# A change to a kernel

A Trainium2 kernel in raw Bass. Each change is traced through the code before it is run; then its result is given, and at the end why.

## The inputs

From the reference program:

~~~python
kernel_name = 'mk_dlrm_tower_d1_rec_r8_5c25bf'
~~~

The reference program's inputs, by name, type and shape:

~~~text
dense_ctx: float32 [1024, 16]
ids: int32 [1024, 39]
tbl_0: float32 [12500, 16]
tbl_1: float32 [1250, 16]
tbl_2: float32 [1000, 16]
tbl_3: float32 [12500, 16]
tbl_4: float32 [12500, 16]
tbl_5: float32 [12500, 16]
tbl_6: float32 [125000, 16]
tbl_7: float32 [125000, 16]
tbl_8: float32 [125000, 16]
tbl_9: float32 [125000, 16]
tbl_10: float32 [1250, 16]
tbl_11: float32 [125000, 16]
tbl_12: float32 [1000, 16]
tbl_13: float32 [1000, 16]
tbl_14: float32 [125000, 16]
tbl_15: float32 [1000, 16]
tbl_16: float32 [1250, 16]
tbl_17: float32 [125000, 16]
tbl_18: float32 [12500, 16]
tbl_19: float32 [12500, 16]
tbl_20: float32 [1000, 16]
tbl_21: float32 [1000, 16]
tbl_22: float32 [125000, 16]
tbl_23: float32 [1250, 16]
tbl_24: float32 [1000, 16]
tbl_25: float32 [1250, 16]
tbl_26: float32 [1250, 16]
tbl_27: float32 [125000, 16]
tbl_28: float32 [12500, 16]
tbl_29: float32 [1250, 16]
tbl_30: float32 [125000, 16]
tbl_31: float32 [1000, 16]
tbl_32: float32 [12500, 16]
tbl_33: float32 [1000, 16]
tbl_34: float32 [1000, 16]
tbl_35: float32 [12500, 16]
tbl_36: float32 [125000, 16]
tbl_37: float32 [1250, 16]
tbl_38: float32 [1250, 16]
W_top1: float32 [400, 512]
b_top1: float32 [512]
W_top2: float32 [512, 256]
b_top2: float32 [256]
W_top3: float32 [256, 1]
L0_rec_f0: float32 [1521, 128]
L0_rec_f1: float32 [4992, 128]
L0_rec_f2: float32 [4992, 128]
~~~

## The kernel

This version passes the check below. Parts that the changes do not touch are left out, as marked.

~~~python
from contextlib import ExitStack
import numpy as np
import concourse.bass as bass
from concourse import mybir
F32 = mybir.dt.float32
F32R = mybir.dt.float32r
U32 = mybir.dt.uint32
ALU = mybir.AluOpType
ACT = mybir.ActivationFunctionType
AX_X = mybir.AxisListType.X
P = 128
B, F, D, G = 1024, 39, 16, 128
H1, H2 = 512, 256
DENSE = 16
TB = P // D
TILES = 4
GCOLS = TILES * P
BATCH = P
GROUPS = BATCH * D // GCOLS
STEPS = GROUPS * TILES
NBATCH = B // BATCH
NGROUP = GROUPS * NBATCH
SHIFTS = F // 2 + 1
SPT = P // F
KT = -(-SHIFTS // SPT)
KR = SPT * F
FX = F + 1
CYCLIC = KR + KT - 1
FB = 4
BANKS = -(-F // FB)
RING = 5
ACT_BANKS = (0, 3, 5, 7)
NA = len(ACT_BANKS)
DVE_BANKS = tuple(q for q in range(BANKS) if q not in ACT_BANKS)
MACS = sum(min(FB, F - FB * q) for q in DVE_BANKS)
CHAINS = 2
TERMS = NA * FB
W1_CHUNKS = 3
S3_BANK, X1_BANK, MISC_BANK = 5, 6, 7
SPLIT = (0, 1, 2)
NS = len(SPLIT)
CIN1_ORDER = (0, 1, 3, 4, 5, 6, 2)
FIRST_AT, FIRST_BANK = (0, 0), 4
PRODUCTS = ((0, 1), (0, 3), (0, 5), (0, 7), (0, 9), (1, 1), (1, 3))
SCALARS = (1, 0)
S3_AT = 5
HIGHS = ((0, 2), (0, 4), (0, 7))
POOL_LOWS = {0: (0, 1), 1: (2,)}
# ... lines 49 to 51 left out
L1_BANKS = ((6, 0, 1, 2), (3, 4, 0, 1))
L2_BANKS = ((6, 2), (3, 4))
L3_BANKS = (5, 2)
GATHERED, SUMMED = 8, 10
TURNS = ((9, 7), (10, 0), (10, 4), (10, 8))
TREE = (8, 4, 2)
def layout_constants():
    mask = (np.arange(P)[:, None] // D == np.arange(TB)[None, :]).astype(np.float32)
    return mask, np.eye(P, dtype=np.float32)
def pair_rows():
    k, i, f = np.ogrid[:KT, :SPT, :F]
    g, h = (f - KT * i) % F, (f + k) % F
    apart = KT * i + k + 0 * f
    return g * F + h, h * F + g, apart
def cin_tower(nc, dense_ctx, ids, tables, w_top1, b_top1, w_top2, b_top2, w_top3,
              w0_pair, w0_mirror, f1, f2, c_mask, c_eye, out):
    with ExitStack() as ctx:
        def sb(name, shape, dt=F32):
            return ctx.enter_context(nc.sbuf_tensor(name, shape, dt))
        def sem(name):
            return ctx.enter_context(nc.semaphore(name))
        w1_high = sb("w1_high", [P, F * G], F32R)
        w1_low = sb("w1_low", [P, F * G], F32R)
        w2 = sb("w2", [P, F, G])
        w0 = sb("w0", [KR, KT, G])
        w0_high = sb("w0_high", [KR, NS, G], F32R)
        w0_low = sb("w0_low", [KR, NS, G], F32R)
        mask = sb("mask", [P, TB])
        eye = sb("eye", [P, P])
        ids_now = sb("ids_now", [P, F], U32)
        x0_in = sb("x0_in", [P, F, D])
        x0_cols = sb("x0_cols", [CYCLIC, BATCH * D])
        x0_first = sb("x0_first", [KR, 2, GCOLS])
        prods = sb("prods", [P, KT, GCOLS])
# ... lines 86 to 89 left out
        x0_scal = sb("x0_scal", [P, 2, TILES, F])
        x0_diag = sb("x0_diag", [P, 2, TILES, TB, FX])
# ... lines 92 to 97 left out
        wt1 = sb("wt1", [P, 3, H1])
        wt1_dense = sb("wt1_dense", [DENSE, H1])
        wt2 = sb("wt2", [P, H1 // P, H2])
        wt3 = sb("wt3", [P, H2 // P])
        bt1 = sb("bt1", [P, H1 // P])
        bt2 = sb("bt2", [P, H2 // P])
# ... lines 104 to 111 left out
        ps = ctx.enter_context(nc.psum_tensor("ps", [P, 8, 512], F32))
        s_ids = sem("ids_loaded")
        s_const = sem("constants_loaded")
        s_w1 = [sem(f"w1_loaded{c}") for c in range(W1_CHUNKS)]
        s_w0 = sem("w0_loaded")
        s_w2 = sem("w2_loaded")
        s_top = sem("mlp_weights_loaded")
        s_gather = sem("rows_gathered")
        s_ones = sem("x0_diag_cleared")
        s_zero = sem("x0_diag_zeroed")
        s_fps = sem("first_factor_in_psum")
        s_w1h = sem("w1_high_ready")
        s_w1l = sem("w1_low_ready")
        s_w0s = sem("w0_folded")
        s_w0h = sem("w0_high_ready")
        s_w0l = sem("w0_low_ready")
        s_turn = sem("x0_transposed")
        s_cols = sem("x0_cols_stored")
        s_cyc = sem("x0_cols_repeated")
        s_first = [sem(f"first_factor_moved{i}") for i in range(2)]
        s_second = [sem(f"second_factor_moved{k}") for k in range(1, KT)]
        s_prod = sem("products_ready")
# ... lines 134 to 140 left out
        s_scal = sem("scalars_stored")
# ... lines 142 to 146 left out
        s_diag = [sem(f"x0_diag_moved{i}") for i in range(2)]
# ... lines 148 to 161 left out
        POOL_PARTS = [i for parts in POOL_LOWS.values() for i in parts]
        def low_ready(gf, i):
            return s_plow, (gf - 1) * len(POOL_PARTS) + POOL_PARTS.index(i) + 1
# ... lines 165 to 168 left out
        def banks_before(kind, n):
            t, q = divmod(n, BANKS)
            return t * len(kind) + sum(1 for k in kind if k < q)
# ... lines 172 to 184 left out
        block = ctx.enter_context(nc.Block())
        @block.sync
        def _(sp):
            sp.dma_start(ids_now[:, :], ids[0:BATCH, :].bitcast(U32)).then_inc(s_ids, 16)
            sp.dma_start(w0_a.rearrange("r (k m) -> r k m", m=G), w0_pair.rearrange("k r m -> r k m")) \
                .then_inc(s_w0, 16)
            sp.dma_start(w0_b.rearrange("r (k m) -> r k m", m=G), w0_mirror.rearrange("k r m -> r k m")) \
# ... lines 192 to 194 left out
            for c in range(W1_CHUNKS):
                sp.dma_start(w1_raw[:, c * n * G:(c + 1) * n * G].rearrange("p (f m) -> p f m", m=G),
                             f1_v[:, c * n:(c + 1) * n, :]).then_inc(s_w1[c], 16)
            sp.dma_start(w2[:, :, :], f2.rearrange("(f g) m -> g f m", g=G)).then_inc(s_w2, 16)
            def load_ids(bt):
                sp.wait_ge(s_gather, bt * (16 * F))
                sp.dma_start(ids_now[:, :], ids[bass.ds(bt * BATCH, BATCH), :].bitcast(U32)) \
                    .then_inc(s_ids, 16)
            def repeat(cols, n):
                for i in range(1, SPT + 1):
                    rows = min(F, CYCLIC - i * F)
                    sp.dma_start(x0_cols[i * F:i * F + rows, cols], x0_cols[0:rows, cols]).then_inc(s_cyc, 16)
                sp.wait_ge(s_cyc, n * (16 * SPT))
            def move_first(j):
                at = j % GROUPS * GCOLS
                for i in range(SPT):
                    row = -KT * i % F
                    sp.dma_start(x0_first[i * F:(i + 1) * F, j % 2, :], x0_cols[row:row + F, at:at + GCOLS]) \
                        .then_inc(s_first[j % 2], 16)
            def move_diag(gf, j):
                sp.wait_ge(s_scal, gf + 1)
                sp.wait_ge(s_s3, gf * TILES - TILES + CREDIT_S3)
                for b in range(TB):
                    rows = slice(b * D, (b + 1) * D)
                    sp.dma_start(x0_diag[rows, j % 2, :, b, 0:F], x0_scal[rows, j % 2, :, :]) \
                        .then_inc(s_diag[j % 2], 16)
            def move(gf, j):
                if j > 0:
                    sp.wait_ge(s_x1, gf)
                if j % GROUPS == 0:
                    move_first(j)
                at = j % GROUPS * GCOLS
                for k in range(1, KT):
                    sp.dma_start(prods[0:KR, k, :], x0_cols[k:k + KR, at:at + GCOLS]).then_inc(s_second[k - 1], 16)
                if j == 0:
                    sp.wait_ge(s_cols, 4)
                    repeat(slice(GCOLS, BATCH * D), 2)
                if j % GROUPS < GROUPS - 1:
                    move_first(j + 1)
            load_ids(1)
            sp.wait_ge(s_cols, 1)
            repeat(slice(0, GCOLS), 1)
            move(0, 0)
            sp.wait_ge(s_ones, 1)
            sp.wait_ge(s_scal, 1)
            for b in range(TB):
                rows = slice(b * D, (b + 1) * D)
                sp.dma_start(x0_diag[rows, 0, :, b, 0:F], x0_scal[rows, 0, :, :]).then_inc(s_diag[0], 16)
            with sp.Fori(0, NBATCH - 2) as bt:
                for j in range(1, GROUPS):
                    move(bt * GROUPS + j, j)
                    move_diag(bt * GROUPS + j, j)
                load_ids(bt + 2)
                sp.wait_ge(s_cols, bt * 4 + 8)
                repeat(slice(0, BATCH * D), bt + 3)
                move(bt * GROUPS + GROUPS, GROUPS)
                move_diag(bt * GROUPS + GROUPS, GROUPS)
            for gf in range((NBATCH - 2) * GROUPS + 1, NGROUP):
                if gf % GROUPS == 0:
                    sp.wait_ge(s_cols, 4 * NBATCH)
                    repeat(slice(0, BATCH * D), NBATCH + 1)
                move(gf, gf % GROUPS or GROUPS)
                move_diag(gf, gf % GROUPS or GROUPS)
            for h in range(2):
                sp.wait_ge(s_oute, h + 1)
                sp.dma_start(out.rearrange("b o -> o b")[:, h * 512:(h + 1) * 512],
                             y_row[:, h * 512:(h + 1) * 512]).then_inc(s_done, 16)
            sp.wait_ge(s_done, 32)
        @block.gpsimd
        def _(pool):
            pool.sem_inc(s_x2, CREDIT_X2)
            def gather(f):
                pool.indirect_dma_start(
                    out=x0_in[:, f, :], out_offset=None, in_=tables[f],
                    in_offset=bass.IndirectOffsetOnAxis(ap=ids_now[:, f:f + 1], axis=0),
                ).then_inc(s_gather, 16)
            def prologue():
                pool.wait_ge(s_ids, 16)
                for f in range(F):
                    gather(f)
            def add_up(bt, u, front=True):
                gf = bt * GROUPS + u // TILES + 1
                if front:
                    for i in POOL_LOWS.get(u % TILES, ()):
                        split_low(pool, gf, i)
                t = terms[:, u % 2]
                pool.wait_ge(s_ya, bt * (STEPS * NA) + NA * (u + 1) + CREDIT_A)
                pool.wait_ge(s_mac, bt * (STEPS * MACS) + MACS * (u + 1) + CREDIT_MAC)
                for i, n in enumerate(TREE):
                    if i:
                        pool.wait_ge(s_tree, bt * (STEPS * len(TREE)) + len(TREE) * u + i)
                    nc.gpsimd.tensor_tensor(t[:, 0:n], t[:, 0:n], t[:, n:2 * n], ALU.add).then_inc(s_tree, 1)
                pool.wait_ge(s_tree, bt * (STEPS * len(TREE)) + len(TREE) * (u + 1))
                pool.wait_ge(s_s3, bt * STEPS + u - 1 + CREDIT_S3)
                nc.gpsimd.tensor_tensor(x2[:, u % 2], t[:, 0], t[:, 1], ALU.add).then_inc(s_x2, 1)
            def share(done, n, steps):
                left = F - done
                return range(done + left * n // steps, done + left * (n + 1) // steps)
            prologue()
            pool.wait_ge(s_ids, 2 * 16)
            pool.wait_ge(s_turn, 4)
            ahead = 12
            for f in range(ahead):
                gather(f)
            for u in range(SUMMED):
                if u < GATHERED:
                    for f in share(ahead, u, GATHERED):
                        gather(f)
                add_up(0, u)
            with pool.Fori(0, NBATCH - 2) as bt:
                pool.wait_ge(s_ids, (bt + 3) * 16)
                pool.wait_ge(s_turn, bt * 4 + 8)
                add_up(bt, SUMMED)
                for n in range(1, STEPS):
                    if n <= GATHERED + STEPS - SUMMED:
                        for f in share(0, n - 1, GATHERED + STEPS - SUMMED):
                            gather(f)
                    add_up(bt, SUMMED + n)
            for u in range(SUMMED, 2 * STEPS):
                add_up(NBATCH - 2, u, u < 2 * STEPS - TILES)
        @block.tensor
        def _(pe):
            pe.sem_inc(s_s3, CREDIT_S3)
            def may_turn(bt, r):
                if r == 0:
                    pe.wait_ge(s_gather, bt * (16 * F) + 2 * (16 * F))
                    pe.wait_ge(s_scal, bt * GROUPS + GROUPS)
                else:
                    pe.wait_ge(s_cols, (bt + 1) * 4 + r)
            def turn(r, bank):
                for i in range(4):
                    mm = nc.tensor.transpose(ps[0:F, bank, i * P:(i + 1) * P],
                                             x0_in[:, :, 4 * r + i], eye[:, :])
                mm.then_inc(s_turn, 1)
            def turn_scalars(gf, j):
                pe.wait_ge(s_const, 16 * 2)
                pe.wait_ge(s_scal, gf)
                if j == GROUPS:
                    pe.wait_ge(s_cols, gf + 4)
                for t in range(TILES):
                    at = (j % GROUPS * TILES + t) * P
                    mm = nc.tensor.transpose(ps[:, MISC_BANK, t * F:(t + 1) * F],
                                             x0_cols[0:F, at:at + P], eye[0:F, 0:F])
                mm.then_inc(s_st, 1)
            def cin1(gf, k, first=False):
                order = range(KT) if first else CIN1_ORDER
                if k == order[0] and not first:
                    pe.wait_ge(s_prod, (gf + 1) * KT)
                if k in SPLIT and not first:
                    i = SPLIT.index(k)
                    pe.wait_ge(*low_ready(gf, i))
                    passes = ((w0_high[:, i, :], prods_high[:, i, :]), (w0_low[:, i, :], prods_high[:, i, :]),
                              (w0_high[:, i, :], prods_low[:, i, :]))
                else:
                    if first:
                        pe.wait_ge(s_prod, k + 1)
                    passes = ((w0[:, k, :], prods[0:KR, k, :]),)
                for n, (w, x) in enumerate(passes):
                    mm = nc.tensor.matmul(ps[:, X1_BANK, :], w, x, start=(k == order[0] and n == 0),
                                          stop=(k == order[-1] and n == len(passes) - 1))
                if k == order[-1]:
                    mm.then_inc(s_x1, 1)
            def cin2(bt, u, q, turn_next):
                n = BANKS * u + q
                old = n - RING
                if old % BANKS in ACT_BANKS:
                    pe.wait_ge(s_ya, bt * (STEPS * NA) + banks_before(ACT_BANKS, old + 1) + CREDIT_A)
                else:
                    pe.wait_ge(s_mac, bt * (STEPS * MACS) + macs_before(old + 1) + CREDIT_MAC)
                if u % TILES == 0 and q == 0:
                    pe.wait_ge(s_x1h, bt * GROUPS + u // TILES + 1)
                    pe.wait_ge(s_x1l, bt * GROUPS + u // TILES + 1)
                par, at = u // TILES % 2, u % TILES * P
                width = min(FB, F - FB * q) * G
                y = ps[:, n % RING, 0:width]
                high = w1_high[:, q * FB * G:q * FB * G + width]
                low = w1_low[:, q * FB * G:q * FB * G + width]
                nc.tensor.matmul(y, x1_high[:, par, at:at + P], high, start=True, stop=False)
                nc.tensor.matmul(y, x1_high[:, par, at:at + P], low, start=False, stop=False)
                if turn_next:
                    may_turn(bt, TURNS.index((u, q)))
                nc.tensor.matmul(y, x1_low[:, par, at:at + P], high, start=False, stop=True) \
                    .then_inc(s_y, 1)
            def sum_s3(bt, u):
                pe.wait_ge(s_x2, bt * STEPS + u - 1 + CREDIT_X2)
                j, t = divmod(u - 2, TILES)
                if t == 0:
                    pe.wait_ge(s_diag[j % 2], (bt * (GROUPS // 2) + j // 2 + 1) * (16 * TB))
                pe.wait_ge(s_s3e, bt * STEPS + u - 2 + CREDIT_S3E)
                nc.tensor.matmul(ps[:, S3_BANK, 0:TB * FX], x2[:, u % 2, :],
                                 x0_diag[:, j % 2, t].rearrange("p b f -> p (b f)"),
                                 start=True, stop=True).then_inc(s_s3, 1)
            def cin3(bt, lo, hi, scalars=NGROUP):
                if lo == 0:
                    pe.wait_ge(s_s3e, bt * STEPS + STEPS + CREDIT_S3E)
                    pe.wait_ge(s_scal, scalars)
                for f in range(lo, hi):
                    mm = nc.tensor.matmul(ps[:, MISC_BANK, 0:BATCH], w2[:, f, :], s3[:, f, :],
                                          start=(f == 0), stop=(f == F - 1))
                if hi == F:
                    mm.then_inc(s_l3, 1)
            def prologue():
                pe.wait_ge(s_const, 16 * 2)
                pe.wait_ge(s_top, 16 * 7)
                for c in range(NBATCH // 4):
                    for i in range(4):
                        mm = nc.tensor.transpose(ps[0:DENSE, c, i * P:(i + 1) * P],
                                                 dense_rows[:, 4 * c + i, :], eye[:, :])
                    mm.then_inc(s_den, 1)
                pe.wait_ge(s_dene, NBATCH // 4)
                pe.wait_ge(s_gather, 16 * F)
                for r in range(4):
                    turn(r, r)
                pe.wait_ge(s_cols, 1)
                turn_scalars(0, 0)
                pe.wait_ge(s_w0s, 1)
                for k in range(KT):
                    cin1(0, k, True)
                pe.wait_ge(s_w0h, NS)
                pe.wait_ge(s_w0l, NS)
                pe.wait_ge(s_w1h, W1_CHUNKS)
                pe.wait_ge(s_w1l, W1_CHUNKS)
                pe.wait_ge(s_cols, 4)
                pe.wait_ge(s_w2, 16)
            def step(bt, u, last):
                tile, j = u % TILES, u // TILES + 1
                front = not (last and j == GROUPS)
                gf = bt * GROUPS + j
                for q in range(BANKS):
                    turns = not last and (u, q) in TURNS
                    if (tile, q) == SCALARS and j == 2:
                        pe.wait_ge(s_r, bt * 2 + CREDIT_R)
                    cin2(bt, u, q, turns)
                    if q == S3_AT and u >= 2:
                        sum_s3(bt, u)
                    if turns:
                        turn(TURNS.index((u, q)), MISC_BANK)
                    if front and (tile, q) == SCALARS:
                        turn_scalars(gf, j)
                    if front and (tile, q) in CIN1:
                        n = CIN1.index((tile, q))
                        if n == KT - 1 and j == GROUPS - 1 and not last:
                            pe.wait_ge(s_cols, bt * 4 + 8)
                        cin1(gf, CIN1_ORDER[n])
                    if u == STEPS + 1 and q in CIN3:
                        part = CIN3.index(q)
                        cin3(bt, F * part // len(CIN3), F * (part + 1) // len(CIN3), gf + 1)
            def layer1(h):
                cols = slice(h * 512, (h + 1) * 512)
                terms1 = [(wt1_dense, dense_t)] + [(wt1[:, k, :], x) for k, x in enumerate((r1, r2, r3))]
                for c, bank in enumerate(L1_BANKS[h]):
                    if h == 0 and bank < RING:
                        pe.wait_ge(s_ya, NBATCH * STEPS * NA + CREDIT_A)
                        pe.wait_ge(s_mac, NBATCH * STEPS * MACS + CREDIT_MAC)
                    for k, (w, x) in enumerate(terms1):
                        mm = nc.tensor.matmul(ps[:, bank, :], w[:, c * P:(c + 1) * P], x[:, cols],
                                              start=(k == 0), stop=(k == len(terms1) - 1))
                    mm.then_inc(s_h1, 1)
            def layer2(h):
                for c, bank in enumerate(L2_BANKS[h]):
                    for k in range(H1 // P):
                        if c == 0:
                            pe.wait_ge(s_h1e, 4 * h + k + 1)
                        mm = nc.tensor.matmul(ps[:, bank, :], wt2[:, k, c * P:(c + 1) * P],
                                              h1[:, h, k, :], start=(k == 0), stop=(k == H1 // P - 1))
                    mm.then_inc(s_h2, 1)
            def layer3(h):
                for k in range(H2 // P):
                    pe.wait_ge(s_h2e, 2 * h + k + 1)
                    mm = nc.tensor.matmul(ps[0:1, L3_BANKS[h], :], wt3[:, k:k + 1], h2[:, h, k, :],
                                          start=(k == 0), stop=(k == H2 // P - 1))
                mm.then_inc(s_out, 1)
            def tail(bt):
                sum_s3(bt, STEPS)
                pe.wait_ge(s_r1, NGROUP)
                layer1(0)
                sum_s3(bt, STEPS + 1)
                layer2(0)
                cin3(bt, 0, F)
                layer3(0)
                pe.wait_ge(s_r, 2 * NBATCH + CREDIT_R)
                layer1(1)
                layer2(1)
                layer3(1)
            prologue_then_batches(pe, step, prologue, tail)
        @block.scalar
        def _(act):
            act.dma_start(eye[:, :], c_eye[:, :]).then_inc(s_const, 16)
            act.dma_start(mask[:, :], c_mask[:, :]).then_inc(s_const, 16)
            act.dma_start(wt1[:, :, :], w_top1[0:3 * P, :].rearrange("(k p) n -> p k n", p=P)) \
                .then_inc(s_top, 16)
            act.dma_start(wt1_dense[:, :], w_top1[3 * P:3 * P + DENSE, :]).then_inc(s_top, 16)
            act.dma_start(wt2[:, :, :], w_top2.rearrange("(k p) n -> p k n", p=P)).then_inc(s_top, 16)
            act.dma_start(wt3[:, :], w_top3[:, :]).then_inc(s_top, 16)
            act.dma_start(bt1[:, :], b_top1[:, :]).then_inc(s_top, 16)
            act.dma_start(bt2[:, :], b_top2[:, :]).then_inc(s_top, 16)
            act.dma_start(dense_rows[:, :, :], dense_ctx.rearrange("(c p) k -> p c k", p=P)) \
                .then_inc(s_top, 16)
            act.sem_inc(s_ya, CREDIT_A)
            act.sem_inc(s_s3e, CREDIT_S3E)
            act.sem_inc(s_r, CREDIT_R)
            def store_cols(bt, r):
                if r == 0:
                    for moved in s_second:
                        act.wait_ge(moved, bt * (GROUPS * 16))
                act.wait_ge(s_turn, bt * 4 + r + 1)
                nc.scalar.activation(
                    x0_cols[0:F, :].rearrange("k (b d) -> k d b", d=D)[:, 4 * r:4 * r + 4, :],
                    ps[0:F, MISC_BANK, :].rearrange("k (d b) -> k d b", d=4), ACT.Copy).then_inc(s_cols, 1)
            def store_first_cols(samples, n):
                act.wait_ge(s_turn, 4)
                nc.scalar.activation(
                    x0_cols[0:F, :].rearrange("k (b d) -> k d b", d=D)[:, :, samples],
                    ps[0:F, 0:4, :].rearrange("k r (d b) -> k (r d) b", d=4)[:, :, samples],
                    ACT.Copy).then_inc(s_cols, n)
            def store_scalars(gf, j, guard):
                act.wait_ge(s_st, gf + 1)
                if guard:
                    act.wait_ge(s_mac, gf * (TILES * MACS) - TILES * MACS + CREDIT_MAC)
                    if j > 1:
                        act.wait_ge(s_s3, gf * TILES - 2 * TILES + 1 + CREDIT_S3)
                nc.scalar.activation(x0_scal[:, j % 2, :, :],
                                     ps[:, MISC_BANK, 0:TILES * F].rearrange("p (t f) -> p t f", f=F),
                                     ACT.Copy).then_inc(s_scal, 1)
            def store_first(bt, j, bank):
                act.wait_ge(s_first[j % 2], (bt * (GROUPS // 2) + j // 2 + 1) * (16 * SPT))
                if j > 0:
                    act.wait_ge(s_r1, bt * GROUPS + j)
                nc.scalar.activation(ps[0:KR, bank, :], x0_first[:, j % 2, :], ACT.Copy).then_inc(s_fps, 1)
# ... lines 524 to 526 left out
            def store_x1(gf, j):
                act.wait_ge(s_x1, gf + 1)
                nc.scalar.activation(x1_high[:, j % 2, :], ps[:, X1_BANK, :], ACT.Copy).then_inc(s_x1h, 1)
# ... lines 530 to 542 left out
            def store_s3(bt, u):
                if u == 2:
                    act.wait_ge(s_r, bt * 2 + CREDIT_R)
                act.wait_ge(s_s3, bt * STEPS + u - 1 + CREDIT_S3)
                at = (u - 2) * TB
                nc.scalar.activation(s3[:, :, at:at + TB],
                                     ps[:, S3_BANK, 0:TB * FX].rearrange("p (b f) -> p f b", f=FX),
                                     ACT.Copy).then_inc(s_s3e, 1)
# ... lines 551 to 556 left out
            def prologue():
                act.wait_ge(s_w0s, 1)
                for i, k in enumerate(SPLIT):
                    nc.scalar.activation(w0_high[:, i, :], w0[:, k, :], ACT.Copy).then_inc(s_w0h, 1)
                n = F // W1_CHUNKS * G
                for c in range(W1_CHUNKS):
                    act.wait_ge(s_w1[c], 16)
                    nc.scalar.activation(w1_high[:, c * n:(c + 1) * n], w1_raw[:, c * n:(c + 1) * n],
                                         ACT.Copy).then_inc(s_w1h, 1)
                for c in range(NBATCH // 4):
                    act.wait_ge(s_den, c + 1)
                    nc.scalar.activation(dense_t[:, c * 512:(c + 1) * 512], ps[0:DENSE, c, :],
                                         ACT.Copy).then_inc(s_dene, 1)
                store_first_cols(slice(0, GCOLS // D), 1)
                store_scalars(0, 0, False)
                store_first_cols(slice(GCOLS // D, BATCH), 3)
                store_first(0, 0, FIRST_BANK)
                store_x1(0, 0)
            def step(bt, u, last):
                tile, j = u % TILES, u // TILES + 1
                front = not (last and j == GROUPS)
                gf = bt * GROUPS + j
                for q in range(BANKS):
                    if q in ACT_BANKS:
                        scale(bt, u, q)
                    if front and (tile, q) == FIRST_AT:
                        store_first(bt, j, X1_BANK)
                    if q == S3_AT + 1 and u >= 2:
                        store_s3(bt, u)
                    if not last and (u, q) in TURNS:
                        store_cols(bt + 1, TURNS.index((u, q)))
                    if front and (tile, q) == SCALARS:
                        store_scalars(gf, j, True)
                    if front and (tile, q) in HIGHS:
                        split_high(gf, HIGHS.index((tile, q)))
                    if front and (tile, q) == STORE_X1:
                        store_x1(gf, j)
                if u == STEPS + 1:
                    store_r(bt)
# ... lines 596 to 609 left out
            def tail(bt):
                store_s3(bt, STEPS)
                store_h1(0)
                store_s3(bt, STEPS + 1)
                store_h2(0)
                store_r(bt)
                store_y(0)
                store_h1(1)
                store_h2(1)
                store_y(1)
# ... lines 620 to 655 left out
            def prologue():
                diag = x0_diag[:, :, :, :, :].rearrange("p a t b f -> p (a t) b f")
                nc.vector.memset(diag[:, :, :, :], 0.0).then_inc(s_zero, 1)
                dve.wait_ge(s_zero, 1)
                dve.wait_ge(s_const, 16 * 2)
                nc.vector.tensor_copy(diag[:, :, :, F], mask[:, :].unsqueeze(1).to_broadcast([P, 2 * TILES, TB])) \
                    .then_inc(s_ones, 1)
                dve.wait_ge(s_w0, 32)
                nc.vector.tensor_tensor(w0[:, :, :].rearrange("r k m -> r (k m)"), w0_a, w0_b, ALU.add) \
                    .then_inc(s_w0s, 1)
                dve.wait_ge(s_w0h, NS)
                for i, k in enumerate(SPLIT):
                    nc.vector.tensor_tensor(w0_low[:, i, :], w0[:, k, :], w0_high[:, i, :].bitcast(F32),
                                            ALU.subtract).then_inc(s_w0l, 1)
                n = F // W1_CHUNKS * G
                for c in range(W1_CHUNKS):
                    dve.wait_ge(s_w1h, c + 1)
                    nc.vector.tensor_tensor(w1_low[:, c * n:(c + 1) * n], w1_raw[:, c * n:(c + 1) * n],
                                            w1_high[:, c * n:(c + 1) * n].bitcast(F32), ALU.subtract) \
                        .then_inc(s_w1l, 1)
                for k in range(KT):
                    multiply(0, 0, k, FIRST_BANK)
                split_x1(0, 0)
            def step(bt, u, last):
                tile, j = u % TILES, u // TILES + 1
                front = not (last and j == GROUPS)
                gf = bt * GROUPS + j
                for q in range(BANKS):
                    if q in DVE_BANKS:
                        mac(bt, u, q)
                    if front and (tile, q) in PRODUCTS:
                        multiply(bt, j, PRODUCTS.index((tile, q)), X1_BANK)
                    if front and (tile, q) == SPLIT_X1:
                        split_x1(gf, j)
            prologue_then_batches(dve, step, prologue, lambda bt: None)
TOP = ("W_top1", "b_top1", "W_top2", "b_top2", "W_top3")
def kernel(**inputs):
    import concourse.bacc as bacc
    from concourse.bass_utils import run_bass_kernel_spmd
    rows, mirror, apart = pair_rows()
    f0 = np.asarray(inputs["L0_rec_f0"])
    w0_pair = np.zeros((KT, SPT, F, G), f0.dtype)
    w0_mirror = np.zeros((KT, SPT, F, G), f0.dtype)
    there, mirrored = apart < SHIFTS, (apart < SHIFTS) & (apart > 0)
    w0_pair[there] = f0[rows[there]]
    w0_mirror[mirrored] = f0[mirror[mirrored]]
    c_mask, c_eye = layout_constants()
    named = {"dense_ctx": inputs["dense_ctx"], "ids": inputs["ids"]}
    named |= {f"tbl_{f}": inputs[f"tbl_{f}"] for f in range(F)}
    named |= {name: inputs[name] for name in TOP}
    for name in ("b_top1", "b_top2", "W_top3"):
        named[name] = np.asarray(inputs[name]).reshape(-1, P).T
# ... lines 708 to 712 left out
    for name, x in named.items():
        a = np.ascontiguousarray(x)
        arrays["in_" + name] = a
        ap[name] = nc.dram_tensor("in_" + name, a.shape, mybir.dt.from_np(a.dtype), kind="ExternalInput").ap()
    out = nc.dram_tensor("out_y", (B, 1), F32, kind="ExternalOutput").ap()
    cin_tower(nc, ap["dense_ctx"], ap["ids"], [ap[f"tbl_{f}"] for f in range(F)],
              *[ap[name] for name in TOP], ap["w0_pair"], ap["w0_mirror"], ap["f1"], ap["f2"],
              ap["c_mask"], ap["c_eye"], out)
    r = run_bass_kernel_spmd(nc, [arrays], core_ids=[0])
    return r.results[0]["out_y"]
~~~

## The check

Each version is built for the chip and then run in the instruction-level simulator with its race detector on. The run must end, and the outputs must be finite and agree with the reference within bounds. A version can fail by a data race, a semaphore race, a deadlock, NaN or inf, wrong values, a read of memory that it has not written, or a refusal by the build. The simulator fills memory that was never written with NaN and refuses most reads of bytes that still belong to an earlier tile.

## Change 1, to the kernel above

~~~diff
--- before.py
+++ after.py
@@ -52,19 +52,29 @@
 L1_BANKS = ((6, 0, 1, 2), (3, 4, 0, 1))
 L2_BANKS = ((6, 2), (3, 4))
 L3_BANKS = (5, 2)
-GATHERED, SUMMED = 8, 10
-TURNS = ((9, 7), (10, 0), (10, 4), (10, 8))
+SAMPLES = P // GROUPS
+FOUR = P // SAMPLES
+FETCHES = -(-F // FOUR)
+AHEAD = 3
 TREE = (8, 4, 2)
 def layout_constants():
     mask = (np.arange(P)[:, None] // D == np.arange(TB)[None, :]).astype(np.float32)
     return mask, np.eye(P, dtype=np.float32)
+def grouped_ids(ids, sizes):
+    padded = np.zeros((B, FETCHES * FOUR), ids.dtype)
+    padded[:, :F] = ids
+    base = np.zeros(FETCHES * FOUR, np.uint32)
+    base[1:F] = np.cumsum(sizes)[:F - 1]
+    grouped = padded.reshape(NBATCH, GROUPS, SAMPLES, FETCHES, FOUR).transpose(0, 4, 2, 1, 3)
+    base = np.broadcast_to(base.reshape(FETCHES, FOUR).T[:, None, None, :], (FOUR, SAMPLES, GROUPS, FETCHES))
+    return grouped.reshape(NBATCH, P, GROUPS * FETCHES), base.reshape(P, GROUPS * FETCHES)
 def pair_rows():
     k, i, f = np.ogrid[:KT, :SPT, :F]
     g, h = (f - KT * i) % F, (f + k) % F
     apart = KT * i + k + 0 * f
     return g * F + h, h * F + g, apart
-def cin_tower(nc, dense_ctx, ids, tables, w_top1, b_top1, w_top2, b_top2, w_top3,
-              w0_pair, w0_mirror, f1, f2, c_mask, c_eye, out):
+def cin_tower(nc, dense_ctx, ids, first_row, tables, w_top1, b_top1, w_top2, b_top2, w_top3,
+              w0_pair, w0_mirror, f1, f2, c_mask, c_eye, rows, out):
     with ExitStack() as ctx:
         def sb(name, shape, dt=F32):
             return ctx.enter_context(nc.sbuf_tensor(name, shape, dt))
@@ -78,8 +88,10 @@
         w0_low = sb("w0_low", [KR, NS, G], F32R)
         mask = sb("mask", [P, TB])
         eye = sb("eye", [P, P])
-        ids_now = sb("ids_now", [P, F], U32)
-        x0_in = sb("x0_in", [P, F, D])
+        ids_now = sb("ids_now", [P, GROUPS * FETCHES], U32)
+        x0_in = sb("x0_in", [P, 2, FETCHES, D])
+        ids_base = sb("ids_base", [P, GROUPS * FETCHES], U32)
+        row_at = sb("row_at", [P, GROUPS * FETCHES], U32)
         x0_cols = sb("x0_cols", [CYCLIC, BATCH * D])
         x0_first = sb("x0_first", [KR, 2, GCOLS])
         prods = sb("prods", [P, KT, GCOLS])
@@ -116,6 +128,7 @@
         s_w0 = sem("w0_loaded")
         s_w2 = sem("w2_loaded")
         s_top = sem("mlp_weights_loaded")
+        s_dense = sem("dense_loaded")
         s_gather = sem("rows_gathered")
         s_ones = sem("x0_diag_cleared")
         s_zero = sem("x0_diag_zeroed")
@@ -125,9 +138,9 @@
         s_w0s = sem("w0_folded")
         s_w0h = sem("w0_high_ready")
         s_w0l = sem("w0_low_ready")
-        s_turn = sem("x0_transposed")
-        s_cols = sem("x0_cols_stored")
-        s_cyc = sem("x0_cols_repeated")
+        s_row = sem("rows_numbered")
+        s_load = sem("x0_cols_loaded")
+        s_put = sem("rows_put_by_table")
         s_first = [sem(f"first_factor_moved{i}") for i in range(2)]
         s_second = [sem(f"second_factor_moved{k}") for k in range(1, KT)]
         s_prod = sem("products_ready")
@@ -185,7 +198,8 @@
         block = ctx.enter_context(nc.Block())
         @block.sync
         def _(sp):
-            sp.dma_start(ids_now[:, :], ids[0:BATCH, :].bitcast(U32)).then_inc(s_ids, 16)
+            sp.dma_start(ids_now[:, :], ids[0].bitcast(U32)).then_inc(s_ids, 16)
+            sp.dma_start(ids_base[:, :], first_row[:, :]).then_inc(s_ids, 16)
             sp.dma_start(w0_a.rearrange("r (k m) -> r k m", m=G), w0_pair.rearrange("k r m -> r k m")) \
                 .then_inc(s_w0, 16)
             sp.dma_start(w0_b.rearrange("r (k m) -> r k m", m=G), w0_mirror.rearrange("k r m -> r k m")) \
@@ -195,16 +209,27 @@
             for c in range(W1_CHUNKS):
                 sp.dma_start(w1_raw[:, c * n * G:(c + 1) * n * G].rearrange("p (f m) -> p f m", m=G),
                              f1_v[:, c * n:(c + 1) * n, :]).then_inc(s_w1[c], 16)
-            sp.dma_start(w2[:, :, :], f2.rearrange("(f g) m -> g f m", g=G)).then_inc(s_w2, 16)
             def load_ids(bt):
-                sp.wait_ge(s_gather, bt * (16 * F))
-                sp.dma_start(ids_now[:, :], ids[bass.ds(bt * BATCH, BATCH), :].bitcast(U32)) \
-                    .then_inc(s_ids, 16)
-            def repeat(cols, n):
-                for i in range(1, SPT + 1):
-                    rows = min(F, CYCLIC - i * F)
-                    sp.dma_start(x0_cols[i * F:i * F + rows, cols], x0_cols[0:rows, cols]).then_inc(s_cyc, 16)
-                sp.wait_ge(s_cyc, n * (16 * SPT))
+                sp.wait_ge(s_row, bt)
+                sp.dma_start(ids_now[:, :], ids[bt].bitcast(U32)).then_inc(s_ids, 16)
+            def load_late():
+                sp.dma_start(w2[:, :, :], f2.rearrange("(f g) m -> g f m", g=G)).then_inc(s_w2, 16)
+                sp.dma_start(wt1[:, :, :], w_top1[0:3 * P, :].rearrange("(k p) n -> p k n", p=P)).then_inc(s_top, 16)
+                sp.dma_start(wt1_dense[:, :], w_top1[3 * P:3 * P + DENSE, :]).then_inc(s_top, 16)
+                sp.dma_start(wt2[:, :, :], w_top2.rearrange("(k p) n -> p k n", p=P)).then_inc(s_top, 16)
+                sp.dma_start(wt3[:, :], w_top3[:, :]).then_inc(s_top, 16)
+                sp.dma_start(bt1[:, :], b_top1[:, :]).then_inc(s_top, 16)
+                sp.dma_start(bt2[:, :], b_top2[:, :]).then_inc(s_top, 16)
+            def put(gf, j):
+                sp.wait_ge(s_gather, gf * (16 * FETCHES) + 16 * FETCHES)
+                sp.dma_start(rows[j % GROUPS].rearrange("(n p) d -> p n d", p=P), x0_in[:, j % 2, :, :]).then_inc(s_put, 16)
+            def load_cols(gf, j):
+                g = j % GROUPS
+                sp.wait_ge(s_put, gf * 16 + 16)
+                source = rows[g].rearrange("(f b) d -> f (b d)", b=SAMPLES)
+                for i in range(SPT + 1):
+                    n = min(F, CYCLIC - i * F)
+                    sp.dma_start(x0_cols[i * F:i * F + n, g * GCOLS:(g + 1) * GCOLS], source[0:n, :]).then_inc(s_load, 16)
             def move_first(j):
                 at = j % GROUPS * GCOLS
                 for i in range(SPT):
@@ -221,40 +246,47 @@
             def move(gf, j):
                 if j > 0:
                     sp.wait_ge(s_x1, gf)
-                if j % GROUPS == 0:
-                    move_first(j)
                 at = j % GROUPS * GCOLS
                 for k in range(1, KT):
                     sp.dma_start(prods[0:KR, k, :], x0_cols[k:k + KR, at:at + GCOLS]).then_inc(s_second[k - 1], 16)
-                if j == 0:
-                    sp.wait_ge(s_cols, 4)
-                    repeat(slice(GCOLS, BATCH * D), 2)
-                if j % GROUPS < GROUPS - 1:
-                    move_first(j + 1)
+            def next_cols(gf, j):
+                sp.wait_ge(s_load, gf * (16 * (SPT + 1)) + 16 * (SPT + 1))
+                move_first(j)
+            def feed(gf, j, more=True):
+                move(gf, j)
+                if more:
+                    put(gf + 1, j + 1)
+                move_diag(gf, j)
+                if more:
+                    load_cols(gf + 1, j + 1)
+                    next_cols(gf + 1, j + 1)
             load_ids(1)
-            sp.wait_ge(s_cols, 1)
-            repeat(slice(0, GCOLS), 1)
+            put(0, 0)
+            load_cols(0, 0)
+            next_cols(0, 0)
             move(0, 0)
             sp.wait_ge(s_ones, 1)
             sp.wait_ge(s_scal, 1)
             for b in range(TB):
-                rows = slice(b * D, (b + 1) * D)
-                sp.dma_start(x0_diag[rows, 0, :, b, 0:F], x0_scal[rows, 0, :, :]).then_inc(s_diag[0], 16)
-            with sp.Fori(0, NBATCH - 2) as bt:
-                for j in range(1, GROUPS):
-                    move(bt * GROUPS + j, j)
-                    move_diag(bt * GROUPS + j, j)
-                load_ids(bt + 2)
-                sp.wait_ge(s_cols, bt * 4 + 8)
-                repeat(slice(0, BATCH * D), bt + 3)
-                move(bt * GROUPS + GROUPS, GROUPS)
-                move_diag(bt * GROUPS + GROUPS, GROUPS)
-            for gf in range((NBATCH - 2) * GROUPS + 1, NGROUP):
-                if gf % GROUPS == 0:
-                    sp.wait_ge(s_cols, 4 * NBATCH)
-                    repeat(slice(0, BATCH * D), NBATCH + 1)
-                move(gf, gf % GROUPS or GROUPS)
-                move_diag(gf, gf % GROUPS or GROUPS)
+                rows_b = slice(b * D, (b + 1) * D)
+                sp.dma_start(x0_diag[rows_b, 0, :, b, 0:F], x0_scal[rows_b, 0, :, :]).then_inc(s_diag[0], 16)
+            put(1, 1)
+            load_cols(1, 1)
+            next_cols(1, 1)
+            move(1, 1)
+            load_late()
+            put(2, 2)
+            move_diag(1, 1)
+            load_cols(2, 2)
+            next_cols(2, 2)
+            for j in range(2, GROUPS + 1):
+                feed(j, j)
+            with sp.Fori(1, NBATCH - 1) as bt:
+                load_ids(bt + 1)
+                for j in range(1, GROUPS + 1):
+                    feed(bt * GROUPS + j, j)
+            for j in range(1, GROUPS):
+                feed((NBATCH - 1) * GROUPS + j, j, j < GROUPS - 1)
             for h in range(2):
                 sp.wait_ge(s_oute, h + 1)
                 sp.dma_start(out.rearrange("b o -> o b")[:, h * 512:(h + 1) * 512],
@@ -263,15 +295,23 @@
         @block.gpsimd
         def _(pool):
             pool.sem_inc(s_x2, CREDIT_X2)
-            def gather(f):
+            def number_rows():
+                pool.tensor_tensor(row_at[:, :], ids_now[:, :], ids_base[:, :], ALU.add).then_inc(s_row, 1)
+            def gather(j, n):
+                at = j % GROUPS * FETCHES + n
                 pool.indirect_dma_start(
-                    out=x0_in[:, f, :], out_offset=None, in_=tables[f],
-                    in_offset=bass.IndirectOffsetOnAxis(ap=ids_now[:, f:f + 1], axis=0),
+                    out=x0_in[:, j % 2, n, :], out_offset=None, in_=tables,
+                    in_offset=bass.IndirectOffsetOnAxis(ap=row_at[:, at:at + 1], axis=0),
                 ).then_inc(s_gather, 16)
             def prologue():
-                pool.wait_ge(s_ids, 16)
-                for f in range(F):
-                    gather(f)
+                pool.wait_ge(s_ids, 32)
+                number_rows()
+                pool.wait_ge(s_row, 1)
+                for j in range(AHEAD):
+                    if j >= 2:
+                        pool.wait_ge(s_put, 16 * (j - 1))
+                    for n in range(FETCHES):
+                        gather(j, n)
             def add_up(bt, u, front=True):
                 gf = bt * GROUPS + u // TILES + 1
                 if front:
@@ -287,50 +327,36 @@
                 pool.wait_ge(s_tree, bt * (STEPS * len(TREE)) + len(TREE) * (u + 1))
                 pool.wait_ge(s_s3, bt * STEPS + u - 1 + CREDIT_S3)
                 nc.gpsimd.tensor_tensor(x2[:, u % 2], t[:, 0], t[:, 1], ALU.add).then_inc(s_x2, 1)
-            def share(done, n, steps):
-                left = F - done
-                return range(done + left * n // steps, done + left * (n + 1) // steps)
+            def gathers(u):
+                t = u % TILES
+                return range(FETCHES * t // TILES, FETCHES * (t + 1) // TILES)
             prologue()
-            pool.wait_ge(s_ids, 2 * 16)
-            pool.wait_ge(s_turn, 4)
-            ahead = 12
-            for f in range(ahead):
-                gather(f)
-            for u in range(SUMMED):
-                if u < GATHERED:
-                    for f in share(ahead, u, GATHERED):
-                        gather(f)
-                add_up(0, u)
-            with pool.Fori(0, NBATCH - 2) as bt:
-                pool.wait_ge(s_ids, (bt + 3) * 16)
-                pool.wait_ge(s_turn, bt * 4 + 8)
-                add_up(bt, SUMMED)
-                for n in range(1, STEPS):
-                    if n <= GATHERED + STEPS - SUMMED:
-                        for f in share(0, n - 1, GATHERED + STEPS - SUMMED):
-                            gather(f)
-                    add_up(bt, SUMMED + n)
-            for u in range(SUMMED, 2 * STEPS):
-                add_up(NBATCH - 2, u, u < 2 * STEPS - TILES)
+            with pool.Fori(0, NBATCH - 1) as bt:
+                for u in range(STEPS):
+                    if u == TILES:
+                        pool.wait_ge(s_ids, bt * 16 + 3 * 16)
+                        pool.wait_ge(s_gather, bt * (16 * FETCHES * GROUPS) + 16 * FETCHES * GROUPS)
+                        number_rows()
+                    if u % TILES == 0:
+                        pool.wait_ge(s_put, (bt * GROUPS + u // TILES + AHEAD - 1) * 16)
+                    add_up(bt, u)
+                    if u == TILES:
+                        pool.wait_ge(s_row, bt + 2)
+                    for n in gathers(u):
+                        gather(u // TILES + AHEAD, n)
+            for u in range(STEPS):
+                if u == 0:
+                    pool.wait_ge(s_put, (NBATCH * GROUPS - 2) * 16)
+                add_up(NBATCH - 1, u, u < STEPS - TILES)
+                if u < TILES:
+                    for n in gathers(u):
+                        gather(u // TILES + AHEAD, n)
         @block.tensor
         def _(pe):
             pe.sem_inc(s_s3, CREDIT_S3)
-            def may_turn(bt, r):
-                if r == 0:
-                    pe.wait_ge(s_gather, bt * (16 * F) + 2 * (16 * F))
-                    pe.wait_ge(s_scal, bt * GROUPS + GROUPS)
-                else:
-                    pe.wait_ge(s_cols, (bt + 1) * 4 + r)
-            def turn(r, bank):
-                for i in range(4):
-                    mm = nc.tensor.transpose(ps[0:F, bank, i * P:(i + 1) * P],
-                                             x0_in[:, :, 4 * r + i], eye[:, :])
-                mm.then_inc(s_turn, 1)
             def turn_scalars(gf, j):
                 pe.wait_ge(s_const, 16 * 2)
                 pe.wait_ge(s_scal, gf)
-                if j == GROUPS:
-                    pe.wait_ge(s_cols, gf + 4)
                 for t in range(TILES):
                     at = (j % GROUPS * TILES + t) * P
                     mm = nc.tensor.transpose(ps[:, MISC_BANK, t * F:(t + 1) * F],
@@ -354,7 +380,7 @@
                                           stop=(k == order[-1] and n == len(passes) - 1))
                 if k == order[-1]:
                     mm.then_inc(s_x1, 1)
-            def cin2(bt, u, q, turn_next):
+            def cin2(bt, u, q, scalars_next):
                 n = BANKS * u + q
                 old = n - RING
                 if old % BANKS in ACT_BANKS:
@@ -371,8 +397,8 @@
                 low = w1_low[:, q * FB * G:q * FB * G + width]
                 nc.tensor.matmul(y, x1_high[:, par, at:at + P], high, start=True, stop=False)
                 nc.tensor.matmul(y, x1_high[:, par, at:at + P], low, start=False, stop=False)
-                if turn_next:
-                    may_turn(bt, TURNS.index((u, q)))
+                if scalars_next:
+                    pe.wait_ge(s_load, (bt * GROUPS + u // TILES + 2) * (16 * (SPT + 1)))
                 nc.tensor.matmul(y, x1_low[:, par, at:at + P], high, start=False, stop=True) \
                     .then_inc(s_y, 1)
             def sum_s3(bt, u):
@@ -395,17 +421,14 @@
                     mm.then_inc(s_l3, 1)
             def prologue():
                 pe.wait_ge(s_const, 16 * 2)
-                pe.wait_ge(s_top, 16 * 7)
+                pe.wait_ge(s_dense, 16)
                 for c in range(NBATCH // 4):
                     for i in range(4):
                         mm = nc.tensor.transpose(ps[0:DENSE, c, i * P:(i + 1) * P],
                                                  dense_rows[:, 4 * c + i, :], eye[:, :])
                     mm.then_inc(s_den, 1)
                 pe.wait_ge(s_dene, NBATCH // 4)
-                pe.wait_ge(s_gather, 16 * F)
-                for r in range(4):
-                    turn(r, r)
-                pe.wait_ge(s_cols, 1)
+                pe.wait_ge(s_load, 16 * (SPT + 1))
                 turn_scalars(0, 0)
                 pe.wait_ge(s_w0s, 1)
                 for k in range(KT):
@@ -414,28 +437,24 @@
                 pe.wait_ge(s_w0l, NS)
                 pe.wait_ge(s_w1h, W1_CHUNKS)
                 pe.wait_ge(s_w1l, W1_CHUNKS)
-                pe.wait_ge(s_cols, 4)
-                pe.wait_ge(s_w2, 16)
             def step(bt, u, last):
                 tile, j = u % TILES, u // TILES + 1
                 front = not (last and j == GROUPS)
                 gf = bt * GROUPS + j
                 for q in range(BANKS):
-                    turns = not last and (u, q) in TURNS
+                    scalars = front and (tile, q) == SCALARS
                     if (tile, q) == SCALARS and j == 2:
                         pe.wait_ge(s_r, bt * 2 + CREDIT_R)
-                    cin2(bt, u, q, turns)
+                    cin2(bt, u, q, scalars)
                     if q == S3_AT and u >= 2:
                         sum_s3(bt, u)
-                    if turns:
-                        turn(TURNS.index((u, q)), MISC_BANK)
-                    if front and (tile, q) == SCALARS:
+                    if scalars:
                         turn_scalars(gf, j)
                     if front and (tile, q) in CIN1:
                         n = CIN1.index((tile, q))
-                        if n == KT - 1 and j == GROUPS - 1 and not last:
-                            pe.wait_ge(s_cols, bt * 4 + 8)
                         cin1(gf, CIN1_ORDER[n])
+                    if u == 1 and q == BANKS - 1:
+                        pe.wait_ge(s_w2, 16)
                     if u == STEPS + 1 and q in CIN3:
                         part = CIN3.index(q)
                         cin3(bt, F * part // len(CIN3), F * (part + 1) // len(CIN3), gf + 1)
@@ -467,6 +486,7 @@
             def tail(bt):
                 sum_s3(bt, STEPS)
                 pe.wait_ge(s_r1, NGROUP)
+                pe.wait_ge(s_top, 16 * 6)
                 layer1(0)
                 sum_s3(bt, STEPS + 1)
                 layer2(0)
@@ -481,32 +501,11 @@
         def _(act):
             act.dma_start(eye[:, :], c_eye[:, :]).then_inc(s_const, 16)
             act.dma_start(mask[:, :], c_mask[:, :]).then_inc(s_const, 16)
-            act.dma_start(wt1[:, :, :], w_top1[0:3 * P, :].rearrange("(k p) n -> p k n", p=P)) \
-                .then_inc(s_top, 16)
-            act.dma_start(wt1_dense[:, :], w_top1[3 * P:3 * P + DENSE, :]).then_inc(s_top, 16)
-            act.dma_start(wt2[:, :, :], w_top2.rearrange("(k p) n -> p k n", p=P)).then_inc(s_top, 16)
-            act.dma_start(wt3[:, :], w_top3[:, :]).then_inc(s_top, 16)
-            act.dma_start(bt1[:, :], b_top1[:, :]).then_inc(s_top, 16)
-            act.dma_start(bt2[:, :], b_top2[:, :]).then_inc(s_top, 16)
             act.dma_start(dense_rows[:, :, :], dense_ctx.rearrange("(c p) k -> p c k", p=P)) \
-                .then_inc(s_top, 16)
+                .then_inc(s_dense, 16)
             act.sem_inc(s_ya, CREDIT_A)
             act.sem_inc(s_s3e, CREDIT_S3E)
             act.sem_inc(s_r, CREDIT_R)
-            def store_cols(bt, r):
-                if r == 0:
-                    for moved in s_second:
-                        act.wait_ge(moved, bt * (GROUPS * 16))
-                act.wait_ge(s_turn, bt * 4 + r + 1)
-                nc.scalar.activation(
-                    x0_cols[0:F, :].rearrange("k (b d) -> k d b", d=D)[:, 4 * r:4 * r + 4, :],
-                    ps[0:F, MISC_BANK, :].rearrange("k (d b) -> k d b", d=4), ACT.Copy).then_inc(s_cols, 1)
-            def store_first_cols(samples, n):
-                act.wait_ge(s_turn, 4)
-                nc.scalar.activation(
-                    x0_cols[0:F, :].rearrange("k (b d) -> k d b", d=D)[:, :, samples],
-                    ps[0:F, 0:4, :].rearrange("k r (d b) -> k (r d) b", d=4)[:, :, samples],
-                    ACT.Copy).then_inc(s_cols, n)
             def store_scalars(gf, j, guard):
                 act.wait_ge(s_st, gf + 1)
                 if guard:
@@ -567,9 +566,7 @@
                     act.wait_ge(s_den, c + 1)
                     nc.scalar.activation(dense_t[:, c * 512:(c + 1) * 512], ps[0:DENSE, c, :],
                                          ACT.Copy).then_inc(s_dene, 1)
-                store_first_cols(slice(0, GCOLS // D), 1)
                 store_scalars(0, 0, False)
-                store_first_cols(slice(GCOLS // D, BATCH), 3)
                 store_first(0, 0, FIRST_BANK)
                 store_x1(0, 0)
             def step(bt, u, last):
@@ -583,8 +580,6 @@
                         store_first(bt, j, X1_BANK)
                     if q == S3_AT + 1 and u >= 2:
                         store_s3(bt, u)
-                    if not last and (u, q) in TURNS:
-                        store_cols(bt + 1, TURNS.index((u, q)))
                     if front and (tile, q) == SCALARS:
                         store_scalars(gf, j, True)
                     if front and (tile, q) in HIGHS:
@@ -700,8 +695,10 @@
     w0_pair[there] = f0[rows[there]]
     w0_mirror[mirrored] = f0[mirror[mirrored]]
     c_mask, c_eye = layout_constants()
-    named = {"dense_ctx": inputs["dense_ctx"], "ids": inputs["ids"]}
-    named |= {f"tbl_{f}": inputs[f"tbl_{f}"] for f in range(F)}
+    tables = [np.asarray(inputs[f"tbl_{f}"]) for f in range(F)]
+    ids, first_row = grouped_ids(np.asarray(inputs["ids"]), [len(t) for t in tables])
+    named = {"dense_ctx": inputs["dense_ctx"], "ids": ids, "first_row": first_row,
+             "tables": np.concatenate(tables, axis=0)}
     named |= {name: inputs[name] for name in TOP}
     for name in ("b_top1", "b_top2", "W_top3"):
         named[name] = np.asarray(inputs[name]).reshape(-1, P).T
@@ -715,8 +712,9 @@
         arrays["in_" + name] = a
         ap[name] = nc.dram_tensor("in_" + name, a.shape, mybir.dt.from_np(a.dtype), kind="ExternalInput").ap()
     out = nc.dram_tensor("out_y", (B, 1), F32, kind="ExternalOutput").ap()
-    cin_tower(nc, ap["dense_ctx"], ap["ids"], [ap[f"tbl_{f}"] for f in range(F)],
+    rows = nc.dram_tensor("x0_rows", (GROUPS, FETCHES * P, D), F32, kind="Internal").ap()
+    cin_tower(nc, ap["dense_ctx"], ap["ids"], ap["first_row"], ap["tables"],
               *[ap[name] for name in TOP], ap["w0_pair"], ap["w0_mirror"], ap["f1"], ap["f2"],
-              ap["c_mask"], ap["c_eye"], out)
+              ap["c_mask"], ap["c_eye"], rows, out)
     r = run_bass_kernel_spmd(nc, [arrays], core_ids=[0])
     return r.results[0]["out_y"]
~~~

### Trace

1. Hunks in order.
 - Constants: SAMPLES, FOUR, FETCHES, AHEAD replace GATHERED, SUMMED and TURNS; `grouped_ids` is new.
 - Tiles: `ids_now` and `x0_in` reshaped; `ids_base`, `row_at` new.
 - Semaphores: `s_dense`, `s_row`, `s_load`, `s_put` arrive; `s_turn`, `s_cols`, `s_cyc` go.
 - SP: `put` (SBUF to DRAM `rows`), `load_cols` (DRAM to `x0_cols`), `next_cols`, `feed`, `load_late`.
 - Pool: `number_rows`, regrouped gathers, new loops.
 - PE: x0 transposes removed, a wait on `s_load` added, `s_w2` and `s_top` waits moved.
 - ACT: `store_cols` and `store_first_cols` removed, weight loads moved to SP.
 - Host: concatenated tables, `first_row`, DRAM `x0_rows`.

2. Constants: GROUPS = 128*16/512 = 4, STEPS = 16, NBATCH = 8, NGROUP = 32, SPT = 3, KT = 7, KR = 117, CYCLIC = 123. SAMPLES = 32, FOUR = 4, FETCHES = 10. `x0_in` holds 320 elements per partition against 624, and the two added tiles hold 40 each, so space shrinks.

3. Layout. Partition p = four*32 + sample, column = group*10 + fetch. `put` sends fetch n to row n*128 + p = (4n + four)*32 + sample, which is f*32 + b. `load_cols` views this as `"(f b) d -> f (b d)"` and takes rows 0 to 38, 512 columns each. Repeats are 39, 39, 39 and 6 rows, total 123. The padded 40th id is 0 with base 0, so the fetch stays in bounds. The index add is uint32 on GpSimd, all one 32-bit dtype, which the Trainium skill gives as an exact integer add. Values and bounds hold.

4. Id semaphore. Two first loads give 32 and the prologue waits 32. `load_ids(1)` waits `s_row` 1 and brings 48; Pool at bt = 0, u = 4 waits 48. The last, bt = 6, waits 144 = 32 + 7*16, and SP loads ids 1 to 7. `row_at` is rewritten only after `s_gather` reaches 640*(bt+1). At that point groups 0 to 3 of the batch are issued (three ahead, one during u = 0..3), so this count is the total issued. Then `pool.wait_ge(s_row, bt + 2)` precedes the next gather. These bytes are protected.

5. `s_put` and `s_load`. `load_cols(gf)` waits `gf*16 + 16` right after its own put, before SP issues another put, so only one put is in flight. `next_cols` waits 64*(gf+1), four DMAs per group, before the next `load_cols`. Both counts are total at the wait. DRAM `rows` slot gf % 4 was read by a `load_cols` whose completion SP already awaited.

6. Gather slots in `x0_in`. Prologue: j = 0 to slot 0 and j = 1 to slot 1 with no wait, j = 2 to slot 0 after `s_put` 16. Loop, group index g: gather g + 3 goes out after `s_put` (g+2)*16, so put g + 1, which read that same slot, is complete. Overwrite order is closed by that wait.

7. Question: does `put` know that its own ten gathers landed? The line is `sp.wait_ge(s_gather, gf * (16 * FETCHES) + 16 * FETCHES)`. At gf = 0 it waits for 160. Pool's prologue issues ten gathers for j = 0, then ten for j = 1 at once: `if j >= 2:` exempts both. All twenty use `.then_inc(s_gather, 16)`. Up to 320 increments may come, and 160 of them let SP pass.

8. Could queue order close it? The Trainium skill states that SWDGE runs a DMA on up to 16 engines that finish independently, each posting +1, and that with two DMAs in flight on one semaphore, a wait for the first count can pass on the later DMA's early increments. One engine may have finished some of the j = 1 gathers while another has not finished j = 0, so 160 can be met with bytes of slot 0 outstanding. Being on one Pool queue does not order completion.

9. Middle trip: while g runs, Pool issues gather g + 3 after put g + 1. Gathers of g + 2 were issued during g - 1 and nothing on Pool waits for them, except `s_gather` at u = 4. So at g = 0, gathers for 2 and 3 can both be in flight while `put(2, 2)` waits for 480; increments of gather 3 can fill it. At u = 4 the total wait settles groups up to 3; then group 4 and, later, group 5 overlap again. The last gather group 31 can also overlap group 30, whose put waits 31*160.

10. Comparison with the old lines: the old prologue issued 39 gathers and Pool then waited `s_ids` 32 and `s_turn` 4. `s_turn` came from transposes behind `pe.wait_ge(s_gather, 16 * F)`, so the next 39 could not add before that wait passed. The removed `s_turn` wait in the loop did the same. The new `s_put` waits trail by one group and do not replace it.

11. Columns. `load_cols(gf+1)` overwrites the slot of group gf - 3. `move(gf)` has waited `s_x1` >= gf, so the earlier products are consumed, and `move_diag` waits `s_scal` gf + 1, after the earlier scalar transposes. `move_first` to slot (gf+1) % 2 also comes after `s_x1` >= gf. The waits inside `multiply` are left out and are not guessed.

12. PE. `cin2` at tile 1, q = 0 waits `s_load` (bt*4 + u//4 + 2)*64, which is the count of group gf = bt*4 + j. SP issues that load after `move_diag(gf-1)`, which needs `s_scal` gf and `s_s3` for (gf-2)*4 sums; the last of those sums is issued at u = 4(gf-2)+1, a group before this wait. No cycle appears. `s_w2` is awaited at u = 1, before `cin3` at u = 17. `s_top` is awaited at 96 for six loads, before `layer1`. `s_dense` 16 precedes the dense transposes.

13. Removed banks: the x0 transposes left banks 0 to 3 and MISC. PE still waits `s_dene` before moving on, and `turn_scalars` waits `s_scal` before rewriting MISC. `cin3` keeps its `s_scal` and `s_s3e` waits.

14. Weighing. Layout, slots, columns and PE waits hold on the printed lines. The fault is the shared `s_gather`: the first `put` waits for 160 while twenty unordered gathers increment it, on every run's program order. The stale data it may let through is a consequence; the wait met by different increments is the first finding. The forecast is a semaphore race on `s_gather` at `put(0, 0)`.

Verdict before the run: it fails with a semaphore race (chance of passing: 10 in 100).

### Result

The version failed with a semaphore race.

~~~text
SemaphoreRace: SP (I-62) waits for semaphore $109 rows_gathered >= 160, which can be met by Pool (I-507) (incremented it to 16), Pool (I-510) (incremented it to 32), Pool (I-513) (incremented it to 48), Pool (I-516) (incremented it to 64), Pool (I-519) (incremented it to 80), Pool (I-522) (incremented it to 96), Pool (I-525) (incremented it to 112), Pool (I-528) (incremented it to 128), Pool (I-531) (incremented it to 144), Pool (I-534) (incremented it to 160) and also by Pool (I-537) (incremented it to 176), Pool (I-540) (incremented it to 192), Pool (I-543) (incremented it to 208), Pool (I-546) (incremented it to 224), Pool (I-549) (incremented it to 240), Pool (I-552) (incremented it to 256), Pool (I-555) (incremented it to 272), Pool (I-558) (incremented it to 288), Pool (I-561) (incremented it to 304), Pool (I-564) (incremented it to 320): on hardware the wait may pass after either.
~~~

## Trying a fix

Steps 7 and 8 found this fault: the wait for 160 on `rows_gathered` can be met by Pool I-507 to I-534, group 0's ten gathers, and by I-537 to I-564, group 1's. Step 9's overlaps repeat it. Each `x0_in` slot needs its own semaphore, so existing `s_put` waits order its reuse.

~~~diff
--- before.py
+++ after.py
@@ -130,5 +130,5 @@
         s_top = sem("mlp_weights_loaded")
         s_dense = sem("dense_loaded")
-        s_gather = sem("rows_gathered")
+        s_gather = [sem(f"rows_gathered{i}") for i in range(2)]
         s_ones = sem("x0_diag_cleared")
         s_zero = sem("x0_diag_zeroed")
@@ -222,5 +222,5 @@
                 sp.dma_start(bt2[:, :], b_top2[:, :]).then_inc(s_top, 16)
             def put(gf, j):
-                sp.wait_ge(s_gather, gf * (16 * FETCHES) + 16 * FETCHES)
+                sp.wait_ge(s_gather[j % 2], gf * (8 * FETCHES) + (16 * FETCHES - j % 2 * (8 * FETCHES)))
                 sp.dma_start(rows[j % GROUPS].rearrange("(n p) d -> p n d", p=P), x0_in[:, j % 2, :, :]).then_inc(s_put, 16)
             def load_cols(gf, j):
@@ -303,5 +303,5 @@
                     out=x0_in[:, j % 2, n, :], out_offset=None, in_=tables,
                     in_offset=bass.IndirectOffsetOnAxis(ap=row_at[:, at:at + 1], axis=0),
-                ).then_inc(s_gather, 16)
+                ).then_inc(s_gather[j % 2], 16)
             def prologue():
                 pool.wait_ge(s_ids, 32)
@@ -336,5 +336,6 @@
                     if u == TILES:
                         pool.wait_ge(s_ids, bt * 16 + 3 * 16)
-                        pool.wait_ge(s_gather, bt * (16 * FETCHES * GROUPS) + 16 * FETCHES * GROUPS)
+                        for gathered in s_gather:
+                            pool.wait_ge(gathered, bt * (8 * FETCHES * GROUPS) + 8 * FETCHES * GROUPS)
                         number_rows()
                     if u % TILES == 0:
~~~

Groups 0 and 1 wait for 160 on separate semaphores, groups 2 and 3 for 320. Gather g + 3 shares a semaphore only with g + 1, whose put Pool has awaited. Before renumbering, each semaphore must reach 320 * (bt + 1), all that was issued. One more semaphore is used. The main risk is a second fault hidden by the first, likely around the left-out aliases `w0_a` and `w1_raw` or the left-out product waits; a pass is more likely. Chance of passing: 72 in 100.

The patched version passed the check.

The run confirms that the fault is cured: each parity has its own count, and gathers for g + 2 and g + 3 may still overlap. It gives up no part of the change. Pool's two waits keep the total that the single wait had. The forecast's risk around `w0_a`, `w1_raw` and the product waits guessed at left-out lines; no such fault showed. No hunk was tested alone, and the patched version was not run on a chip.

## Why change 1 failed

The deciding rule is a skill page's: DMAs in flight on one semaphore can fill each other's count, since their engines finish independently. The original kernel was protected by Pool's `s_turn` waits, behind transposes gated by `s_gather`.

A chip would be exposed too: `put` could copy `x0_in` rows that have not landed. No chip run shows it (not run).

The trace in hindsight. Steps 7 and 8 decided it. Step 9 correctly found the same overlap for groups 2 and 3, where `put` waits for 480, and for groups 30 and 31; the message names only the first wait. The patched version separates these by parity.

Step 5 is false in "right after its own put": inside `feed`, and for group 2, `move_diag` stands between `put` and `load_cols`. The claim that only one put is in flight survives, since `load_cols` still waits before the next put.

The pass clears the layout, slots and `s_load` counts under the check only. Step 11 left `multiply` open, and step 12's "No cycle appears" depends on an order partly left out in `prologue_then_batches`.

To carry over. When a gather is reorganised so that several groups are in flight, check for each wait on a shared DMA semaphore whether the next group's DMAs are ordered neither after that wait nor after the completion of the DMAs that it counts; a slot-reuse wait one group behind gives neither order. Either order is enough: Pool's total wait on `s_gather` at `u == TILES` orders group 4's gathers after group 3's increments, so group 4 cannot fill the count that `put(3, 3)` waits for.
